# A change to a kernel

A Trainium2 kernel in Tile for eight cores. Each change is traced through the code before it is run; then its result is given, and at the end why.

## The inputs

From the reference program:

~~~python
kernel_name = 'mk_adaln_d1_jaxref_r8_c9245c'
~~~

The reference program's inputs, by name, type and shape, before any split over the cores:

~~~text
L0_attn_x: bfloat16 [4, 256, 256]
L0_attn_Wq: bfloat16 [256, 256]
L0_attn_bq: bfloat16 [256]
L0_attn_Wk: bfloat16 [256, 256]
L0_attn_bk: bfloat16 [256]
L0_attn_Wv: bfloat16 [256, 256]
L0_attn_bv: bfloat16 [256]
L0_attn_Wo: bfloat16 [256, 256]
L0_attn_bo: bfloat16 [256]
L0_ffn_router_weight: bfloat16 [64, 256]
L0_ffn_gate_up_proj: bfloat16 [64, 256, 192]
L0_ffn_down_proj: bfloat16 [64, 96, 256]
L0_c: bfloat16 [4, 256]
L0_wmod: bfloat16 [256, 1536]
~~~

## The kernel

This version passes the check below.

~~~python
import numpy as np
import ml_dtypes
import concourse.bass as bass
import concourse.tile as tile
from concourse import mybir
from concourse.libnrt import PhysicalAddress, get_dma_mask_from_physical, logical_to_physical_core_id
BF = mybir.dt.bfloat16
F32 = mybir.dt.float32
ACT = mybir.ActivationFunctionType
ALU = mybir.AluOpType
AX = mybir.AxisListType
ET = mybir.EngineType
GROUP = [list(range(8))]
def input_shard_spec():
    return {
        "L0_attn_x": (("core_a", "core_b"), None, None),
        "L0_c": (("core_a", "core_b"), None),
    }
def _tables():
    bf = ml_dtypes.bfloat16
    i = np.arange(128)
    ident = np.eye(128)
    tri = np.where(i[None, :] <= i[:, None], 0.0, -1e30)
    ltri = (i[:, None] < i[None, :]).astype(np.float64)
    blk = np.zeros((128, 128))
    blk[i, i // 16] = 1.0
    blk[i, 24 + i // 16] = 1.0
    cst = np.concatenate([tri, tri.T, ltri, -ident, blk, i[:, None] <= i[None, :]], axis=1)
    inv = 1.0 / 10000.0 ** (np.arange(8, dtype=np.float32) / np.float32(8))
    fr = np.arange(256, dtype=np.float32)[:, None] * inv[None, :]
    d = np.arange(128) % 16
    sgn = np.where(np.arange(128) % 2 == 0, -1.0, 1.0)[:, None]
    cos = np.cos(fr)[:, d // 2].T * 0.5
    sin = np.sin(fr)[:, d // 2].T * 0.5 * sgn
    par = (np.arange(128) // 16) % 2
    trig = np.zeros((2, 128, 1024))
    for hf in range(2):
        ca, sa = cos[:, hf * 128:hf * 128 + 128], sin[:, hf * 128:hf * 128 + 128]
        ms = [(par == e)[:, None] for e in range(2)]
        trig[hf] = np.concatenate([ca, cos[:, 0:128], sa, sin[:, 0:128]] + [t_ * m for m in ms for t_ in (ca, sa)], axis=1)
    core = np.zeros((8, 128, 16), np.float32)
    for p in range(8):
        core[p, :, 0] = 0.0 if p % 2 else -1e30
        core[p, :, 1:9] = (np.arange(8) < p)[None, :]
        core[p, :, 9] = p % 2
    return ident.astype(bf), cst.astype(bf), trig.astype(bf), core
def kernel(tc: tile.TileContext, ins: dict, outs: list) -> None:
    nc = tc.nc
    x, c = ins["L0_attn_x"], ins["L0_c"]
    wmod = ins["L0_wmod"]
    out = outs[0]
    id_np, cst_np, trig_np, core_np = _tables()
    id_d = nc.inline_tensor(id_np, name="k_id")
    cst_d = nc.inline_tensor(cst_np, name="k_cst")
    trig_d = nc.inline_tensor(trig_np, name="k_trig")
    core_d = nc.inline_tensor(core_np, name="k_core")
    V, A, P, G, SP = nc.vector, nc.scalar, nc.tensor, nc.gpsimd, nc.sync
    with tc.sbuf_pool(name="sb", bufs=1) as sb, tc.psum_pool(name="ps", bufs=6) as pp, tc.psum_pool(name="p1", bufs=1) as p1, \
            tc.sbuf_pool(name="wk", bufs=3) as wk, \
            tc.manual_schedule(engines={ET.PE, ET.Activation, ET.DVE, ET.Pool, ET.SP}):
        def bank(shape, dt=F32, name="pb"):
            return pp.tile(shape, dt, name=name, tag="bank")
        def S(shape, dt, name):
            return sb.tile(shape, dt, name=name)
        xb = S([128, 2, 256], BF, "xb")
        ident_t = S([128, 128], BF, "ident")
        ident = ident_t[:]
        crow = S([1, 256], BF, "crow")
        wnat = {nm: S([128, 2, 256], BF, "n" + nm) for nm in ("Wq", "Wk", "Wv", "Wo")}
        wm = S([128, 2, 1536], BF, "wm")
        cst = S([128, 6, 128], BF, "cst")
        trig = S([128, 1024], BF, "trig")
        trigk = trig[:, 0:512].rearrange("p (r t) -> p r t", r=2)
        trigq = trig[:, 512:1024].rearrange("p (s r t) -> p s r t", s=2, r=2)
        core = S([128, 16], F32, "core")
        rnat = S([64, 256], BF, "rnat")
        brow = S([2, 256], BF, "brow")
        bro2 = S([2, 256], BF, "bro2")
        brw2 = S([2, 256], BF, "brw2")
        def wsrc(nm):
            return ins["L0_attn_" + nm][:, :].rearrange("(k p) f -> p k f", p=128)
        zt = S([128, 512], BF, "zt")
        V.memset(zt[:], 0.0)
        ones = S([128, 128], BF, "ones")
        V.memset(ones[:], 1.0)
        mhalf = S([128, 1], F32, "mhalf")
        G.memset(mhalf[:], -0.5)
        warm = S([1, 1], F32, "warm")
        A.dma_start(out=crow[:], in_=c[:, :])
        A.dma_start(out=ident, in_=id_d[:, :])
        A.activation(warm[:], zt[0:1, 0:1], ACT.Tanh)
        A.dma_start(out=brow[0:1, :], in_=ins["L0_attn_bk"][:].unsqueeze(0))
        A.dma_start(out=brow[1:2, :], in_=ins["L0_attn_bq"][:].unsqueeze(0))
        SP.dma_start(out=xb[:, 0, :], in_=x[0, 0:128, :])
        SP.dma_start(out=xb[:, 1, :], in_=x[0, 128:256, :])
        SP.dma_start(out=wnat["Wq"][:], in_=wsrc("Wq"))
        SP.dma_start(out=wm[:, :, 0:512], in_=wmod[:, 0:512].rearrange("(k p) f -> p k f", p=128))
        G.dma_start(out=wnat["Wk"][:], in_=wsrc("Wk"))
        G.dma_start(out=bro2[0:1, :], in_=ins["L0_attn_bv"][:].unsqueeze(0))
        vpid = V.partition_id()
        xown = xb[:, bass.ds(vpid % 2, 1), :].squeeze(1)
        pid = SP.partition_id()
        SP.dma_start(out=trig[:], in_=trig_d[bass.ds(pid % 2, 1), :, :].squeeze(0))
        SP.dma_start(out=cst[:], in_=cst_d[:, :].rearrange("p (a b) -> p a b", a=6))
        SP.dma_start(out=wnat["Wv"][:], in_=wsrc("Wv"))
        SP.dma_start(out=core[:], in_=core_d[bass.ds(pid, 1), :, :].squeeze(0))
        SP.dma_start(out=wm[:, :, 512:1536], in_=wmod[:, 512:1536].rearrange("(k p) f -> p k f", p=128))
        SP.dma_start(out=wnat["Wo"][:], in_=wsrc("Wo"))
        SP.dma_start(out=rnat[:], in_=ins["L0_ffn_router_weight"][:, :])
        fy = p1.tile([128, 512], F32, name="fy", tag="y")
        def filler(n, fb=fy):
            for _ in range(n):
                P.matmul(fb[:], zt[:, 0:128], zt[:], start=True, stop=True)
        gu_d = ins["L0_ffn_gate_up_proj"]
        dn_d = ins["L0_ffn_down_proj"]
        NL = 8
        eg = 64 // NL
        gu = [S([128, eg, 2, 2, 96], BF, f"gu{g}") for g in range(NL)]
        dn = S([128, 48, 256], BF, "dn")
        dv = dn_d.rearrange("e i h -> (e i) h").rearrange("(j p) h -> p j h", p=128)
        def load_gu(eng, g):
            eng.dma_start(out=gu[g][:].rearrange("p e k w i -> p e (k w i)"), in_=gu_d[g * eg:(g + 1) * eg, :, :].rearrange("e (p k) f -> p e (k f)", k=2))
        for g in range(NL - 1):
            load_gu(SP, g)
        def load_dn(eng, a, b):
            eng.dma_start(out=dn[:, a:b, :], in_=dv[:, a:b, :])
        load_dn(SP, 24, 30)
        tri, triT, ltri, nident, blk, keep = (cst[:, i, :] for i in range(6))
        xh = S([128, 2, 256], BF, "xh")
        st = S([128, 3, 6], F32, "st")
        mv = S([128, 3, 2], F32, "mv")
        rs = S([128, 3], F32, "rs")
        ve = S([128, 3], F32, "ve")
        def stats(i, src):
            V.bn_stats(st[:, i, :], src)
            V.bn_aggr(mv[:, i, :], st[:, i, :])
            V.tensor_scalar(ve[:, i:i + 1], mv[:, i, 1:2], 1e-5, None, ALU.add)
            G.tensor_tensor(rs[:, i:i + 1], ve[:, i:i + 1], mhalf[:], ALU.pow)
        filler(5)
        stats(1, xb[:, 0, :])
        cps = bank([128, 2], F32, "cps")
        for k in range(2):
            P.matmul(cps[:, k:k + 1], crow[0:1, k * 128:(k + 1) * 128], ones[0:1, 0:1], start=True, stop=True)
        filler(2)
        cth = S([128, 2], F32, "cth")
        A.activation(cth[:], cps[:], ACT.Tanh, scale=0.5)
        cs2 = S([128, 2], F32, "cs2")
        csf = S([128, 2], F32, "csf")
        csb = S([128, 2, 2], BF, "csb")
        stats(0, xown)
        V.scalar_tensor_tensor(cs2[:], cth[:], 1.0, cps[:], ALU.add, ALU.mult)
        V.tensor_scalar(csb[:, :, 0], cs2[:], 0.5, None, ALU.mult)
        G.tensor_scalar(csf[:], cs2[:], 0.5, None, ALU.mult)
        G.tensor_tensor(csb[:, :, 1], csf[:], csb[:, :, 0], ALU.subtract)
        V.tensor_scalar(xh[:, 1, :], xb[:, 0, :], mv[:, 1, 0:1], rs[:, 1:2], ALU.subtract, ALU.mult)
        V.tensor_scalar(xh[:, 0, :], xown, mv[:, 0, 0:1], rs[:, 0:1], ALU.subtract, ALU.mult)
        b2 = brow[:].rearrange("r (a two) -> r a two", two=2)
        s2 = brw2[:].rearrange("r (a two) -> r a two", two=2)
        G.tensor_copy(s2[:, :, 0], b2[:, :, 1])
        G.tensor_copy(s2[:, :, 1], b2[:, :, 0])
        G.dma_start(out=bro2[1:2, :], in_=ins["L0_attn_bo"][:].unsqueeze(0))
        wT = {nm: S([128, 2, 256], BF, "T" + nm) for nm in ("Wk", "Wq")}
        wR = {nm: S([128, 2, 256], BF, "R" + nm) for nm in ("Wk", "Wq")}
        def wtr(nm):
            ps = bank([128, 2, 256], BF, "t" + nm)
            for o in range(2):
                for k in range(2):
                    P.transpose(ps[:, k, o * 128:(o + 1) * 128], wnat[nm][:, o, k * 128:(k + 1) * 128], ident)
            A.copy(wT[nm][:], ps[:])
            pv = ps[:].rearrange("p k (a two) -> p (k a) two", two=2)
            rv = wR[nm][:].rearrange("p k (a two) -> p (k a) two", two=2)
            A.copy(rv[:, :, 0], pv[:, :, 1])
            A.copy(rv[:, :, 1], pv[:, :, 0])
        mps = p1.tile([128, 12], F32, name="mps", tag="o")
        modc = S([128, 12], F32, "modc")
        def mod_mm(j, base, step, parts=1, dst=mps):
            n = 2 * parts
            for i in range(n):
                k, q = divmod(i, parts)
                P.matmul(dst[:, j:j + 1], wm[:, k, base:base + 127 * step + 1:step], csb[:, k, q:q + 1], start=(i == 0), stop=(i == n - 1))
        wtr("Wk")
        wtr("Wq")
        hps = bank([128, 2, 2, 128], BF, "hps")
        hT = S([128, 2, 2, 128], BF, "hT")
        for b in (1, 0):
            for k in range(2):
                P.transpose(hps[:, k, b, :], xh[:, b, k * 128:(k + 1) * 128], ident)
        for j in range(4):
            mod_mm(j, j * 128, 1)
        V.tensor_copy(modc[:, 0:2], mps[:, 0:2])
        V.tensor_scalar(modc[:, 2:4], mps[:, 2:4], 1.0, None, ALU.add)
        for k in range(2):
            V.tensor_scalar(hT[:, k], hps[:, k], modc[:, 2 + k:3 + k], modc[:, k:k + 1], ALU.mult, ALU.add)
        bps = bank([128, 2, 4], BF, "bps")
        for k in range(2):
            P.transpose(bps[:, k, 0:2], brow[:, k * 128:(k + 1) * 128], ident[0:2, 0:2])
            P.transpose(bps[:, k, 2:4], brw2[:, k * 128:(k + 1) * 128], ident[0:2, 0:2])
        bcol = S([128, 2, 4], F32, "bcol")
        V.tensor_copy(bcol[:], bps[:])
        qx = S([128, 2, 2, 128], BF, "qx")
        kT = S([128, 2, 2, 128], BF, "kT")
        def qk_mm(t):
            os = slice(t * 128, t * 128 + 128)
            kps = bank([128, 2, 256], F32, f"kps{t}")
            qps = bank([128, 2, 128], F32, f"qps{t}")
            for k in range(2):
                for r, w_ in enumerate((wT, wR)):
                    P.matmul(kps[:, r, :], w_["Wk"][:, k, os], hT[:, k].rearrange("p b t -> p (b t)"), start=(k == 0 and r == 0), stop=(k == 1), skip_group_check=True)
            for r, w_ in enumerate((wT, wR)):
                for k in range(2):
                    P.matmul(qps[:, r, :], w_["Wq"][:, k, os], hT[:, k, 0, :], start=(k == 0), stop=(k == 1))
            return kps, qps
        def qk_rope(t, kps, qps):
            qb = wk.tile([128, 2, 128], BF, name=f"qb{t}", tag="qb")
            kt = wk.tile([128, 2, 256], BF, name=f"kt{t}", tag="kt")
            if t == 0:
                for r in range(2):
                    V.scalar_tensor_tensor(kt[:, r, :], kps[:, r, :], bcol[:, t, 2 * r:2 * r + 1], trigk[:, r, :], ALU.add, ALU.mult)
            else:
                kb = wk.tile([128, 2, 256], BF, name=f"kb{t}", tag="kb")
                for r in range(2):
                    A.activation(kb[:, r, :], kps[:, r, :], ACT.Identity, bias=bcol[:, t, 2 * r:2 * r + 1])
                V.tensor_tensor(kt[:], kb[:], trigk, ALU.mult)
            for r in range(2):
                A.activation(qb[:, r, :], qps[:, r, :], ACT.Identity, bias=bcol[:, t, 2 * r + 1:2 * r + 2])
            V.tensor_tensor(kT[:, t].rearrange("p b t -> p (b t)"), kt[:, 0, :], kt[:, 1, :], ALU.add)
            qt = wk.tile([128, 2, 2, 128], BF, name=f"qt{t}", tag="qt")
            V.tensor_tensor(qt[:], qb[:].unsqueeze(1).broadcast_to([128, 2, 2, 128]), trigq, ALU.mult)
            V.tensor_tensor(qx[:, t], qt[:, :, 0, :], qt[:, :, 1, :], ALU.add)
        kq0 = qk_mm(0)
        kq1 = qk_mm(1)
        qk_rope(0, *kq0)
        qk_rope(1, *kq1)
        psv = bank([128, 2, 256], BF, "wtv")
        for o in range(2):
            for k in range(2):
                P.transpose(psv[:, k, o * 128:(o + 1) * 128], wnat["Wv"][:, o, k * 128:(k + 1) * 128], ident)
        wvT = S([128, 2, 256], BF, "wvT")
        A.copy(wvT[:], psv[:])
        filler(5)
        woS = S([128, 2, 256], BF, "woS")
        dgs = S([128, 4, 128], BF, "dgs")
        vx = S([128, 2, 16, 17], BF, "vx")
        G.memset(vx[:, 0, :, 16:17], 1.0)
        G.tensor_copy(vx[:, 1, :, 16], core[:, 9:10].broadcast_to([128, 16]))
        def v_mm(b):
            for k in range(2):
                P.matmul(vps[:, b, :], hT[:, k, b, :], wvT[:, k, :], start=(k == 0), stop=(k == 1))
        m4 = S([128, 2, 2, 2, 2, 2], F32, "m4")
        def pass1(t, pr):
            sps = [bank([128, 2, 2, 128], F32, f"sp{t}{pr}{r}") for r in range(2)]
            for s in range(2):
                for r in range(2):
                    rg = 2 * pr + r
                    rows = slice(32 * rg, 32 * rg + 32)
                    P.matmul(sps[r][:, s].rearrange("p b t -> p (b t)"), qx[rows, t, s, :], kT[rows, t].rearrange("p b t -> p (b t)"), start=(s == 0), stop=False, tile_position=(32 * rg, 0), skip_group_check=True)
            for r in range(2):
                P.matmul(sps[r][:, :, 0, :], ident, tri.unsqueeze(1).broadcast_to([128, 2, 128]), start=False, stop=True, skip_group_check=True)
            for r in range(2):
                V.tensor_reduce(m4[:, t, pr, r], sps[r][:], AX.X, ALU.max)
        mpad = [S([128, 128], BF, f"mpad{t}") for t in range(2)]
        mT = [S([128, 128], BF, f"mT{t}") for t in range(2)]
        for t in range(2):
            G.memset(mpad[t][:], 0.0)
        def mmax(t):
            mv_ = m4[:, t].rearrange("p a r s b -> p (a r) s b")
            mp4 = mpad[t][:].rearrange("p (r j) -> p r j", r=4)
            V.scalar_tensor_tensor(mp4[:, :, 0:2], mv_[:, :, :, 1], core[:, 0:1], mv_[:, :, :, 0], ALU.add, ALU.max)
            V.tensor_scalar(mp4[:, :, 2:4], mp4[:, :, 0:2], core[:, 0:1], None, ALU.subtract)
        def mtr(t):
            mtp = bank([128, 128], BF, f"mtp{t}")
            P.transpose(mtp[:], mpad[t][:], ident)
            V.tensor_copy(mT[t][:], mtp[:])
        pT = S([128, 2, 4, 2, 2, 128], BF, "pT")
        def pass2(t, pr):
            sps = [bank([128, 2, 2, 128], F32, f"st{t}{pr}{r}") for r in range(2)]
            for b in range(2):
                for s in range(2):
                    for r in range(2):
                        rg = 2 * pr + r
                        rows = slice(32 * rg, 32 * rg + 32)
                        P.matmul(sps[r][:, b, s, :], kT[rows, t, b, :], qx[rows, t, s, :], start=(b == 0 and s == 0), stop=False, tile_position=(32 * rg, 0), skip_group_check=True)
            for b in range(2):
                for s in range(2):
                    for r in range(2):
                        rg = 2 * pr + r
                        rows = slice(32 * rg, 32 * rg + 32)
                        col = 32 * rg + 2 * b + s
                        P.matmul(sps[r][:, b, s, :], nident[rows, col:col + 1].broadcast_to([32, 128]), mT[t][rows, :], start=False, stop=False, tile_position=(32 * rg, 0), skip_group_check=True)
            for r in range(2):
                rg = 2 * pr + r
                P.matmul(sps[r][:, 0], ident, triT.unsqueeze(1).broadcast_to([128, 2, 128]), start=False, stop=True, skip_group_check=True)
                A.activation(pT[:, t, rg].rearrange("p b s q -> p (b s q)"), sps[r][:].rearrange("p b s q -> p (b s q)"), ACT.Exp)
        def direct(t, pr, masked):
            sps = [bank([128, 2, 2, 128], F32, f"sd{t}{pr}{r}") for r in range(2)]
            for b in range(2):
                for s in range(2):
                    for r in range(2):
                        rg = 2 * pr + r
                        rows = slice(32 * rg, 32 * rg + 32)
                        P.matmul(sps[r][:, b, s, :], kT[rows, t, b, :], qx[rows, t, s, :], start=(b == 0 and s == 0), stop=not masked, tile_position=(32 * rg, 0), skip_group_check=True)
            for r in range(2):
                rg = 2 * pr + r
                if masked:
                    P.matmul(sps[r][:, 0], ident, triT.unsqueeze(1).broadcast_to([128, 2, 128]), start=False, stop=True, skip_group_check=True)
                A.activation(pT[:, t, rg].rearrange("p b s q -> p (b s q)"), sps[r][:].rearrange("p b s q -> p (b s q)"), ACT.Exp)
        def mask(t, pr, eng=V):
            pv = pT[:, t, 2 * pr:2 * pr + 2, 0]
            eng.tensor_tensor(pv, pv, keep.unsqueeze(1).unsqueeze(1).broadcast_to([128, 2, 2, 128]), ALU.mult)
        sq = S([128, 2, 4, 128], BF, "sq")
        mx2 = S([16, 2], F32, "mx2")
        okt = S([16, 1], BF, "okt")
        oki = S([1, 1], mybir.dt.int32, "oki")
        ops_ = []
        rec = S([128, 16], F32, "rec")
        ob = S([128, 16, 16], BF, "ob")
        oT = S([128, 2, 128], BF, "oT")
        def av_mm(t):
            ops_.append(p1.tile([128, 8, 17], F32, name="ops0", tag="o") if t == 0 else bank([128, 8, 17], F32, "ops1"))
            for rg in range(4):
                for s in range(2):
                    h = t * 8 + rg * 2 + s
                    for b in range(2):
                        P.matmul(ops_[t][:, h - 8 * t, :], pT[:, t, rg, b, s, :], vx[:, b, h, :], start=(b == 0), stop=(b == 1))
        def av_rec(t):
            hs = slice(8 * t, 8 * t + 8)
            V.reciprocal(rec[:, hs], ops_[t][:, :, 16])
        def av_norm(t):
            hs = slice(8 * t, 8 * t + 8)
            V.tensor_tensor(ob[:, hs, :], ops_[t][:, :, 0:16], rec[:, hs].unsqueeze(2).broadcast_to([128, 8, 16]), ALU.mult)
        def av_flip(t):
            otp = bank([128, 128], BF, f"otp{t}")
            P.transpose(otp[:], ob[:, 8 * t:8 * t + 8, :].rearrange("p h d -> p (h d)"), ident)
            V.tensor_copy(oT[:, t, :], otp[:])
        for t, eng in ((0, G), (1, V)):
            eng.tensor_tensor(sq[:, t, 2:4, :], kT[:, t], kT[:, t], ALU.mult)
            eng.tensor_tensor(sq[:, t, 0:2, :], qx[:, t], qx[:, t], ALU.mult)
        direct(0, 0, False)
        direct(0, 1, False)
        for j in range(4):
            mod_mm(4 + j, (512 if j < 2 else 1280) + (j % 2) * 128, 1, parts=2)
        filler(1)
        sg4 = S([128, 4], F32, "sg4")
        ab4 = S([128, 4], F32, "ab4")
        gcol = S([128, 4], F32, "gcol")
        xo = S([128, 256], BF, "xo")
        V.tensor_copy(xo[:], xown)
        V.tensor_scalar(sg4[:], mps[:, 4:8], 0.0, -0.5, ALU.is_ge, ALU.add)
        V.scalar_tensor_tensor(ab4[:], sg4[:], 4.0, mps[:, 4:8], ALU.mult, ALU.mult)
        V.scalar_tensor_tensor(gcol[:], ab4[:], 0.5, sg4[:], ALU.max, ALU.mult)
        nb = bank([16, 3, 128], F32, "nb")
        for t in range(2):
            for i in range(2):
                P.matmul(nb[:, 0, :], blk[:, 16 * t:16 * t + 16], sq[:, t, i, :], start=(t == 0 and i == 0), stop=(t == 1), skip_group_check=True)
            P.matmul(nb[:, 1:3, :], blk[:, 16 * t:16 * t + 16], sq[:, t, 2:4, :], start=False, stop=(t == 1), skip_group_check=True)
        V.tensor_reduce(mx2[:, 0:1], nb[:, 0, :], AX.X, ALU.max)
        V.tensor_reduce(mx2[:, 1:2], nb[:, 1:3, :], AX.XY, ALU.max)
        V.tensor_scalar(okt[:], mx2[:, 0:1], mx2[:, 1:2], 6400.0, ALU.mult, ALU.is_le)
        direct(1, 0, False)
        vps = bank([128, 2, 256], F32, "vps")
        v_mm(0)
        v_mm(1)
        direct(1, 1, True)
        okp = bank([1, 2], F32, "okp")
        P.matmul(okp[:, 0:1], ones[0:16, 0:1], okt[:], start=True, stop=True)
        filler(2)
        mask(0, 0)
        mask(0, 1)
        V.tensor_copy(vx[:, 0, :, 0:16], vps[:, 0].rearrange("p (h d) -> p h d", h=16))
        V.tensor_copy(oki[:], okp[:, 0:1])
        V.tensor_scalar(vx[:, 1, :, 0:16], vps[:, 1].rearrange("p (h d) -> p h d", h=16), core[:, 9:10], None, ALU.mult)
        for o in range(2):
            G.tensor_scalar(woS[:, o, :], wnat["Wo"][:, o, :], gcol[:, o:o + 1], None, ALU.mult)
        mask(1, 0, G)
        for o in range(4):
            G.tensor_scalar(dgs[:, o, :], ident, gcol[:, o:o + 1], None, ALU.mult)
        identf = S([128, 128], F32, "identf")
        G.tensor_copy(identf[:], ident)
        corb = S([1, 8], BF, "corb")
        G.tensor_copy(corb[:], core[0:1, 1:9])
        fin = S([128, 8, 256], BF, "fin")
        engs = (ET.PE, ET.Activation, ET.DVE)
        nok = nc.values_load(oki[0:1, 0:1], engines=engs)
        with tc.If(nok != 16, preferred_fallthrough_block=False):
            for t in range(2):
                for pr in range(2):
                    pass1(t, pr)
                mmax(t)
                mtr(t)
                for pr in range(2):
                    pass2(t, pr)
        aps = p1.tile([128, 256], F32, name="aps", tag="y")
        P.matmul(aps[:], ident, xo[:], start=True, stop=False, skip_group_check=True)
        av_mm(0)
        av_rec(0)
        av_norm(0)
        wops = bank([128, 2, 256], BF, "wops")
        for o in range(2):
            for k in range(2):
                P.transpose(wops[:, k, o * 128:(o + 1) * 128], woS[:, o, k * 128:(k + 1) * 128], ident)
        bps2 = bank([128, 2, 2], BF, "bps2")
        for k in range(2):
            P.transpose(bps2[:, k, :], bro2[:, k * 128:(k + 1) * 128], ident[0:2, 0:2])
        woT = S([128, 2, 256], BF, "woT")
        A.copy(woT[:], wops[:])
        bcb = S([128, 2, 2], BF, "bcb")
        A.copy(bcb[:], bps2[:])
        av_mm(1)
        av_rec(1)
        av_norm(1)
        av_flip(0)
        rps = bank([128, 2, 64], BF, "rps")
        for k in range(2):
            P.transpose(rps[:, k, :], rnat[:, k:k + 255:2], ident[0:64, 0:64])
        av_flip(1)
        for k in range(2):
            P.matmul(aps[:], bcb[:, k, 0:1].broadcast_to([128, 128]), woT[:, k, :], start=False, stop=False, skip_group_check=True)
        for o in range(2):
            P.matmul(aps[:, o * 128:(o + 1) * 128], bcb[:, o, 1:2].broadcast_to([128, 128]), dgs[:, o, :], start=False, stop=False, skip_group_check=True)
        P.matmul(aps[:], oT[:, 0, :], woT[:, 0, :], start=False, stop=False, skip_group_check=True)
        P.matmul(aps[:], oT[:, 1, :], woT[:, 1, :], start=False, stop=True, skip_group_check=True)
        A.activation(warm[:], zt[0:1, 0:1], ACT.Silu)
        x1 = S([128, 256], F32, "x1")
        fb = bank([128, 512], F32, "fill")
        filler(3, fb)
        gbp = bank([128, 256], F32, "gbp")
        for o in range(2):
            P.matmul(gbp[:, o * 128:(o + 1) * 128], ones[:], dgs[:, 2 + o, :], start=True, stop=True)
        mps2 = bank([128, 4], F32, "mps2")
        for j in range(4):
            mod_mm(j, (768 if j < 2 else 1024) + (j % 2), 2, dst=mps2)
        rwT = S([128, 2, 64], F32, "rwT")
        gb = S([128, 256], F32, "gb")
        A.copy(modc[:, 8:10], mps2[:, 0:2])
        A.activation(modc[:, 10:12], mps2[:, 2:4], ACT.Copy, bias=1.0)
        A.copy(rwT[:], rps[:])
        A.copy(gb[:], gbp[:])
        stats(2, aps[:])
        xc = S([128, 256], F32, "xc")
        V.tensor_scalar(xc[:], aps[:], mv[:, 2, 0:1], None, ALU.subtract)
        A.copy(x1[:], aps[:])
        dr = S([128, 128], F32, "dr")
        V.tensor_scalar(dr[:], identf[:], rs[:, 2:3], None, ALU.mult)
        h2ps = [bank([128, 128], F32, f"h2ps{k}") for k in range(2)]
        h2b = S([128, 2, 128], BF, "h2b")
        h2f = S([128, 2, 128], F32, "h2f")
        for k in range(2):
            P.matmul(h2ps[k][:], xc[:, k:k + 255:2], dr[:], start=True, stop=True)
        for k in range(2):
            V.tensor_scalar(h2b[:, k, :], h2ps[k][:], modc[:, 10 + k:11 + k], modc[:, 8 + k:9 + k], ALU.mult, ALU.add)
        for k in (1, 0):
            A.activation(h2f[:, k, :], h2ps[k][:], ACT.Identity, scale=modc[:, 10 + k:11 + k], bias=modc[:, 8 + k:9 + k])
        hU = S([128, 64, 96], BF, "hU")
        hW = S([128, 64, 96], BF, "hW")
        hWT = S([128, 48, 128], BF, "hWT")
        wtb = S([128, 64], F32, "wtb")
        yps = ypb = None
        def gate_up(g, fuse=False):
            gp = bank([128, 4, 96], F32, f"gp{g}")
            up = bank([128, 4, 96], F32, f"up{g}")
            gt, el = divmod(4 * g, eg)
            for k in range(2):
                for w, dst in enumerate((gp, up)):
                    P.matmul(dst[:], h2b[:, k, :], gu[gt][:, el:el + 4, k, w, :], start=(k == 0), stop=(k == 1))
            sg = wk.tile([128, 4, 96], BF, name=f"sg{g}", tag="sg")
            A.activation(sg[:], gp[:], ACT.Silu)
            if fuse:
                for e in range(4):
                    V.scalar_tensor_tensor(hW[:, 4 * g + e, :], sg[:, e, :], wtb[:, 4 * g + e:4 * g + e + 1], up[:, e, :], ALU.mult, ALU.mult)
            else:
                V.tensor_tensor(hU[:, 4 * g:4 * g + 4, :], sg[:], up[:], ALU.mult)
        def weigh(g):
            es = slice(4 * g, 4 * g + 4)
            V.tensor_tensor(hW[:, es, :], hU[:, es, :], wtb[:, es].unsqueeze(2).broadcast_to([128, 4, 96]), ALU.mult)
        def flip(g):
            pt = bank([128, 3, 128], BF, f"pt{g}")
            flat = hW[:, 4 * g:4 * g + 4, :].rearrange("p e i -> p (e i)")
            for j in range(3):
                P.transpose(pt[:, j, :], flat[:, j * 128:(j + 1) * 128], ident)
            A.copy(hWT[:, 3 * g:3 * g + 3, :], pt[:])
        LAST = (12, 13, 14)
        def down(g):
            for j in range(3 * g, 3 * g + 3):
                if g in LAST:
                    P.matmul(ypb[:], hWT[:, j, :], dns[:, j - 36, :], start=(j == 36), stop=(j == 44))
                else:
                    P.matmul(yps[:], hWT[:, j, :], dn[:, j, :], start=(j == 24), stop=(j == 23))
        lg = S([128, 64], F32, "lg")
        m8 = S([128, 8], F32, "m8")
        lg2 = S([128, 64], F32, "lg2")
        msk = S([128, 64], BF, "msk")
        nmx = S([128, 1], F32, "nmx")
        cnt = S([1, 64], BF, "cnt")
        call = S([1, 8, 64], BF, "call")
        th = S([128, 64], F32, "th")
        om = S([128, 64], F32, "om")
        em = S([128, 64], F32, "em")
        den = S([128, 1], F32, "den")
        gate_up(0)
        gate_up(1)
        lps = p1.tile([128, 64], F32, name="lps", tag="o")
        for k in range(2):
            P.matmul(lps[:], h2f[:, k, :], rwT[:, k, :], start=(k == 0), stop=(k == 1))
        V.tensor_copy(lg[:], lps[:])
        V.max(m8[:], lg[:])
        gate_up(2)
        V.match_replace(lg2[:], m8[:], lg[:], -3e38)
        V.tensor_scalar(nmx[:], m8[:, 0:1], -0.5, None, ALU.mult)
        V.tensor_tensor(msk[:], lg2[:], lg[:], ALU.is_lt)
        gate_up(3)
        A.activation(th[:], lg[:], ACT.Tanh, bias=nmx[:], scale=0.5)
        gate_up(4)
        cps2 = p1.tile([1, 64], F32, name="cps2", tag="o")
        P.matmul(cps2[:], ones[:, 0:1], msk[:], start=True, stop=True)
        V.tensor_copy(cnt[:], cps2[:])
        with tc.collective(replica_groups=GROUP, shared_outs=[call[:]], sems=1) as cc:
            (recv,) = cc.sems
            inc = cc.remote_dma_broadcast_einops(call[:], cnt[:], remote_sem=recv, repeat="R p f -> S p R f")
            V.tensor_copy(gu[NL - 1][0:1, 0, 0, 0, 0:1], cnt[:, 0:1])
            load_gu(SP, NL - 1)
            for a, b in ((36, 48), (30, 36), (0, 12), (12, 24)):
                load_dn(SP, a, b)
            cc.wait_inc(recv, inc, acquire=[call[:]])
        G.memset(fin[:], 0.0)
        dns = S([128, 9, 256], BF, "dns")
        for j in range(9):
            G.tensor_tensor(dns[:, j, :], dn[:, 36 + j, :], gb[:], ALU.mult)
        V.tensor_scalar(om[:], th[:], -1.0, 1.0, ALU.mult, ALU.add)
        gate_up(5)
        V.reciprocal(om[:], om[:])
        gate_up(6)
        V.scalar_tensor_tensor(em[:], th[:], 1.0, om[:], ALU.add, ALU.mult)
        gate_up(7)
        V.scalar_tensor_tensor(em[:], em[:], 1.0, msk[:], ALU.mult, ALU.mult, accum_out=den[:])
        gate_up(8)
        V.reciprocal(den[:], den[:])
        gate_up(9)
        V.tensor_scalar(em[:], em[:], den[:], None, ALU.mult)
        pps = p1.tile([128, 64], F32, name="pps", tag="o")
        P.matmul(pps[:], ltri, msk[:], start=True, stop=False)
        for r in range(8):
            P.matmul(pps[:], corb[0:1, r:r + 1].broadcast_to([1, 128]), call[0:1, r, :], start=False, stop=(r == 7))
        V.scalar_tensor_tensor(wtb[:], pps[:], 127.5, em[:], ALU.is_lt, ALU.mult)
        yps = p1.tile([128, 256], F32, name="yps", tag="y")
        ypb = p1.tile([128, 256], F32, name="ypb", tag="o")
        weigh(8)
        gate_up(10, True)
        flip(8)
        weigh(9)
        gate_up(11, True)
        flip(9)
        gate_up(12, True)
        flip(10)
        weigh(0)
        gate_up(13, True)
        flip(11)
        weigh(1)
        gate_up(14, True)
        flip(12)
        gate_up(15, True)
        ahead = [2, 3, 4, 5, 6, 7]
        flips = [13, 14, 15, 0, 1, 2, 3, 4, 5, 6, 7]
        downs = [8, 9, 10, 11, 15, 0, 1, 2, 3, 4, 5, 6, 7]
        flip(flips.pop(0))
        while flips:
            if ahead:
                weigh(ahead.pop(0))
            flip(flips.pop(0))
            down(downs.pop(0))
        for g in downs + list(LAST):
            down(g)
        z = S([128, 256], F32, "z")
        V.tensor_tensor(z[:], yps[:], gb[:], ALU.mult)
        V.tensor_tensor(z[:], z[:], x1[:], ALU.add)
        x2 = S([128, 256], BF, "x2")
        V.tensor_tensor(x2[:], ypb[:], z[:], ALU.add)
        ov = out.rearrange("b (s t) f -> t (b s) f", s=2)
        SP.dma_start(out=ov[:, 0, :], in_=x2[:])
        with tc.collective(replica_groups=GROUP, shared_outs=[fin[:]], sems=1) as cc:
            (recv,) = cc.sems
            for arm in tc.SwitchCoreId([ET.Pool]):
                rank = arm.logical % 8
                node4 = arm.node_id_4
                root = logical_to_physical_core_id(arm.logical - rank, node4, trn_type="TRN2")
                pa = PhysicalAddress.from_phys(root)
                mask = get_dma_mask_from_physical(arm.pa.phys, root)
                if rank:
                    cc.remote_dma(fin[:, rank, :], x2[:], remote_sem=recv, pid=pa.pnc, routing_id=pa.rid, dma_engine_mask=mask)
                else:
                    cc.wait_entry_barrier(synchronizes=[fin[:]])
                    total = 0
                    for r in range(1, 8):
                        src = logical_to_physical_core_id(arm.logical + r, node4, trn_type="TRN2")
                        total += bin(get_dma_mask_from_physical(src, root)).count("1")
                    cc.wait_inc(recv, total, acquire=[fin[:]])
        SP.dma_start(out=ov[:, 1:4, :], in_=fin[:, 1:4, :])
        A.dma_start(out=ov[:, 4:8, :], in_=fin[:, 4:8, :])
~~~

## The check

Each version is built for the chip and then run in the instruction-level simulator with its race detector on. The run must end, and the outputs must be finite and agree with the reference within bounds. A version can fail by a data race, a semaphore race, a deadlock, NaN or inf, wrong values, a read of memory that it has not written, or a refusal by the build. The simulator fills memory that was never written with NaN and refuses most reads of bytes that still belong to an earlier tile. Tile gives a tile its slot at its first write; tiles of one tag take their slots in the order in which the code first writes them, while other ready work may be reordered; a deadlock over slots is found when the kernel is built.

## Change 1, to the kernel above

~~~diff
--- before.py
+++ after.py
@@ -124,7 +124,6 @@
             load_gu(SP, g)
         def load_dn(eng, a, b):
             eng.dma_start(out=dn[:, a:b, :], in_=dv[:, a:b, :])
-        load_dn(SP, 24, 30)
         tri, triT, ltri, nident, blk, keep = (cst[:, i, :] for i in range(6))
         xh = S([128, 2, 256], BF, "xh")
         st = S([128, 3, 6], F32, "st")
@@ -516,18 +515,18 @@
         with tc.collective(replica_groups=GROUP, shared_outs=[call[:]], sems=1) as cc:
             (recv,) = cc.sems
             inc = cc.remote_dma_broadcast_einops(call[:], cnt[:], remote_sem=recv, repeat="R p f -> S p R f")
-            V.tensor_copy(gu[NL - 1][0:1, 0, 0, 0, 0:1], cnt[:, 0:1])
-            load_gu(SP, NL - 1)
-            for a, b in ((36, 48), (30, 36), (0, 12), (12, 24)):
-                load_dn(SP, a, b)
             cc.wait_inc(recv, inc, acquire=[call[:]])
+        V.tensor_scalar(om[:], th[:], -1.0, 1.0, ALU.mult, ALU.add)
+        gate_up(5)
+        V.reciprocal(om[:], om[:])
+        V.tensor_copy(gu[NL - 1][0:1, 0, 0, 0, 0:1], om[0:1, 0:1])
+        load_gu(SP, NL - 1)
+        for a, b in ((24, 30), (36, 48), (30, 36), (0, 12), (12, 24)):
+            load_dn(SP, a, b)
         G.memset(fin[:], 0.0)
         dns = S([128, 9, 256], BF, "dns")
         for j in range(9):
             G.tensor_tensor(dns[:, j, :], dn[:, 36 + j, :], gb[:], ALU.mult)
-        V.tensor_scalar(om[:], th[:], -1.0, 1.0, ALU.mult, ALU.add)
-        gate_up(5)
-        V.reciprocal(om[:], om[:])
         gate_up(6)
         V.scalar_tensor_tensor(em[:], th[:], 1.0, om[:], ALU.add, ALU.mult)
         gate_up(7)
~~~

### Trace

1. Hunk by hunk.
 - Hunk 1 deletes `load_dn(SP, 24, 30)`, the early SP load of `dn[:, 24:30, :]`.
 - Hunk 2 takes the `gu[7]` marker copy, `load_gu(SP, 7)` and four `dn` loads out of the first collective, leaving the broadcast and `cc.wait_inc`.
 - Hunk 2 also moves the first `om` write, `gate_up(5)` and the `om` reciprocal above `G.memset(fin[:], 0.0)`. The marker now reads `om[0:1, 0:1]` instead of `cnt`, and five `dn` loads follow.
 - No tile, tag, shape or named semaphore is added.

2. Is all of `dn` still written before it is read? The pairs are (24,30), (36,48), (30,36), (0,12), (12,24): 6+12+6+12+12 = 48 columns, no overlap and no hole. The first reader is `G.tensor_tensor(dns[:, j, :], dn[:, 36 + j, :], gb[:], ALU.mult)`: j=0 reads column 36, j=4 reads 40, j=8 reads 44, all inside (36,48). That load stands above the loop, so Tile sees a write and then a read. `down(8)` reads columns 24 to 26 and starts `yps` at `j == 24`. `down(15)` reads 45 to 47, and the last, `down(7)`, reads 21 to 23. All come after the loads in the code. The deleted early load leaves no unwritten byte.

3. Is `gu[7]` complete for its readers? With `eg = 8`, `gate_up(14)` gives divmod(56, 8) = (7, 0) and `gate_up(15)` gives (7, 4); both come far later. `gate_up(5)` gives divmod(20, 8) = (2, 4), so it uses `gu[2]`, loaded by the early loop over 0 to 6. The moved `gate_up(5)` therefore does not need the load now behind it.

4. Is the new marker legal and written? `gu[7]` is [128, 8, 2, 2, 96], so `[0:1, 0, 0, 0, 0:1]` is [1, 1], as is `om[0:1, 0:1]`. It is an SBUF fp32 to bf16 copy on the Vector engine, both sides on partition 0. `om` is first written from `th`, then by `V.reciprocal(om[:], om[:])`, and then copied. On the value: `nmx` is minus half the row maximum, so `th` is at most 0 up to rounding, `1 - th` lies near 1 to 2, and its reciprocal is finite. The DMA overwrites the element anyway.

5. Could the copy read `om` stale, or the DMA land before the marker? The Trainium skill's Vector engine page warns that the drain does not make a same-engine read after write safe without a semaphore. These are tracked tile accesses outside any critical section, so Tile generates the waits: reciprocal to copy on `om`, and copy to SP load on `gu[7]`. The later `em` instruction only reads `om`, so the new reader causes no conflict.

6. Can the new delay close a cycle? SP's `gu[7]` load waits for the marker, which waits for `gate_up(5)` and the reciprocal. Those need `gu[2]`, `h2b`, two bank slots, `sg` and `th`. The Pool dns loop waits for SP's (36,48) load. Does `gate_up(5)` need Pool's dns? It reads neither `dns` nor `fin`; dns is first consumed in `down(12)`. The chain PE/ACT, DVE, SP, Pool is acyclic.

7. Do slots change order? Bank first writes still run `gp4`, `up4`, `gp5`, `up5`, `gp6`, since memset and dns take no bank. With six slots, `gp5` follows three pairs whose readers are earlier ACT and DVE instructions. Tag "o" still goes `lps`, `cps2`, `pps`. PE and ACT streams are the same; on DVE only the marker moves behind the reciprocal. No PSUM conflict is added.

8. Does the emptied collective lose a partner of its wait? The removed lines contain neither `recv` nor `call`. The increment comes from `cc.remote_dma_broadcast_einops(call[:], cnt[:], remote_sem=recv, ...)`, and `cc.wait_inc(recv, inc, acquire=[call[:]])` keeps its count. `cnt` is written by `V.tensor_copy(cnt[:], cps2[:])` before it. The engine carrying the wait is not printed. If it is SP, the loads now stand behind the receive; the broadcast on every core needs `cnt`, not those loads, so every receive can complete. `pps` still reads `call` after the acquire.

9. Does `fin` lose protection? Its memset keeps its place after the first collective and before the dns loop on Pool, and the second collective, with its `shared_outs=[fin[:]]` and rank 0's `cc.wait_entry_barrier(synchronizes=[fin[:]])`, stands unchanged behind it. The final SP output stores follow the loads in queue order, and their data, `x2` and `fin`, depends on those loads anyway.

10. Weighing: no fault was found; the change postpones loads and arithmetic stays equal. The riskiest access is the marker write of `gu[7]` from `om`, closed by the preceding `V.reciprocal(om[:], om[:])` and the following tracked `load_gu(SP, NL - 1)`. The remaining doubt is the unseen engine of the wait, for which step 8 shows no cycle in the SP case. The forecast is a pass.

Verdict before the run: it passes the check (chance of passing: 91 in 100).

### Result

The version passed the check.

## Why change 1 passed

A near version read memory that it had not written, or went out of bounds:

~~~text
concourse.bass_interp.WorkerFailure: Worker process crashed during simulation: 2 (exit code 1), 3 (exit code 1), 5 (exit code 1), 8 (exit code 1)
Worker 2 raised RuntimeError: Attempt to read data for sbuf tensor dn_161 (id: 33) accessed memory that's uninitialized
(The other workers' errors are in this exception's `raised`, and on stderr.)
~~~

From that version to this one:

~~~diff
--- before.py
+++ after.py
@@ -517,8 +517,4 @@
             inc = cc.remote_dma_broadcast_einops(call[:], cnt[:], remote_sem=recv, repeat="R p f -> S p R f")
             cc.wait_inc(recv, inc, acquire=[call[:]])
-        G.memset(fin[:], 0.0)
-        dns = S([128, 9, 256], BF, "dns")
-        for j in range(9):
-            G.tensor_tensor(dns[:, j, :], dn[:, 36 + j, :], gb[:], ALU.mult)
         V.tensor_scalar(om[:], th[:], -1.0, 1.0, ALU.mult, ALU.add)
         gate_up(5)
@@ -528,4 +524,8 @@
         for a, b in ((24, 30), (36, 48), (30, 36), (0, 12), (12, 24)):
             load_dn(SP, a, b)
+        G.memset(fin[:], 0.0)
+        dns = S([128, 9, 256], BF, "dns")
+        for j in range(9):
+            G.tensor_tensor(dns[:, j, :], dn[:, 36 + j, :], gb[:], ALU.mult)
         gate_up(6)
         V.scalar_tensor_tensor(em[:], th[:], 1.0, om[:], ALU.add, ALU.mult)
~~~

The weakest place is the first reader of `dn`, the Pool loop `G.tensor_tensor(dns[:, j, :], dn[:, 36 + j, :], gb[:], ALU.mult)`, which reads columns 36 to 44. Change 1 takes every `dn` load out of the code above the first collective's end: the early `load_dn(SP, 24, 30)` is deleted and the other four leave the collective. In this version `for a, b in ((24, 30), (36, 48), (30, 36), (0, 12), (12, 24)):` stands above the loop, and its pair (36, 48) writes all nine columns. Tile tracks that write and makes Pool wait for the DMA. In the kernel before the change, the load of (36, 48) inside the collective stood above the loop too.

The near version has the same lines with the loop in front of the loads. No earlier write of `dn` existed for Tile to order the read behind, and worker 2 reported that `dn_161` was uninitialized. The message names no instruction, but the loop is the only read of `dn` above the loads in that version, so the fault lies in it, likely at j=0, column 36.

The rule comes from the code order together with the language: a dependency goes from an access to those traced before it. A load traced later can only follow the read. The delay closes no cycle, since `gate_up(5)` uses `gu[2]`, loaded early, and nothing before the marker needs `dns`.

On a chip. No chip run of this version is shown, and a pass in the simulator leaves that open.

The trace in hindsight. Step 2 decided it: the (36, 48) load covers columns 36 to 44 and stands above the `dns` loop, exactly what the near version lacks. Step 6 closed the chain through Pool.

One clause of step 9 is false: a core's `fin` does not depend on that core's own loads, since it holds the memset and, on rank 0, the peers' `x2`; the verdict does not rest on it. The sum 6+12+6+12+12 = 48 and the `gate_up` indices hold when recounted.

Step 8 assumed that some engine carries the wait, which is false: `cc.wait_inc` by default executes nothing and holds no engine. This core's later accesses of `call` wait for the count, and the loads on SP do not touch `call`, so the SP doubt of steps 8 and 10 is empty. The pass agrees with that and with steps 3 to 5 on the marker and `gu[7]`.

To carry over. When DMA loads are moved later in Tile code, find the first reader of each moved slice, on every engine, and check that its load still precedes it in the code; Tile cannot order a read behind a write traced after it.
